# Gram matrix and row sums of the context in the cross-attention kernel: from a split into rounded and residual parts to direct fp32 products, with the loads and synchronisation around them

A Trainium2 kernel in raw Bass, reviewed for correctness before it was run.

## The reference

~~~python
import numpy as np
import jax
import jax.numpy as jnp
def _softmax(x, axis=-1):
    return jax.nn.softmax(x, axis=axis)
def _gelu(x):
    return jax.nn.gelu(x, approximate=True)
def _silu(x):
    return jax.nn.silu(x)
def _sigmoid(x):
    return jax.nn.sigmoid(x)
def _layernorm(x, axis=-1, eps=1e-05):
    m = jnp.mean(x, axis=axis, keepdims=True)
    v = jnp.var(x, axis=axis, keepdims=True)
    return (x - m) / jnp.sqrt(v + eps)
def _scatter_add(tgt, idx, src, axis=0):
    return tgt.at[idx].add(src)
def _segment_sum(src, seg, n):
    return jax.ops.segment_sum(src, seg, n)
kernel_name = 'mk_xattn_seq_d1_seqx_r4_5ea32c'
def setup_inputs(seed: int=0):
    np.random.seed(seed)
    _w = jnp.asarray
    def _rec_inputs():
        import jax
        import jax.numpy as jnp
        _rk = jax.random.key(seed)
        x = -0.000125 + 0.9999 * jax.random.normal(jax.random.fold_in(_rk, 1), (32, 128, 1024), jnp.float32)
        _lenS = 128 - jax.random.randint(jax.random.fold_in(_rk, 7), (32,), 0, max(1, 128 // 4) + 1, jnp.int32)
        _lenS2 = 128 - jax.random.randint(jax.random.fold_in(_rk, 8), (32,), 0, max(1, 128 // 4) + 1, jnp.int32)
        _ctx_4096P = jax.random.normal(jax.random.fold_in(_rk, 11), (32, 16, 1024), jnp.float32)
        _ctx_4096c = jax.random.dirichlet(jax.random.fold_in(_rk, 511), 0.3 * jnp.ones((16,), jnp.float32), (32, 128))
        _ctx_4096t = jnp.einsum('bsk,bkd->bsd', _ctx_4096c, _ctx_4096P)
        _ctx_4096t = _ctx_4096t * jax.lax.rsqrt(jnp.mean(jnp.square(_ctx_4096t)) + 1e-12) * 0.953939
        ctx_4096 = -1.52775e-05 + 0.999936 * (_ctx_4096t + 0.3 * jax.random.normal(jax.random.fold_in(_rk, 611), (32, 128, 1024), jnp.float32))
        return (x, ctx_4096)
    x, ctx_4096 = _rec_inputs()
    def _L0_xattn_setup():
        import jax, jax.numpy as jnp
        import numpy as np
        NUM_HEADS = 8
        EPS = 1e-05
        def _conv1x1(W, b, t):
            return jnp.einsum('oc,bcl->bol', W, t) + b[None, :, None]
        key = jax.random.key(seed)
        ks = jax.random.split(key, 12)
        B, C, E, L = (16, 128, 128, 1024)
        s = lambda k, shape, sc=1.0: jax.random.normal(k, shape, dtype=jnp.float32) * sc
        return {'x': s(ks[0], (B, E, L)), 'y': s(ks[1], (B, C, L)), 'Wq': s(ks[2], (E, C), 0.02), 'bq': jnp.zeros((E,), jnp.float32), 'Wk': s(ks[3], (E, C), 0.02), 'bk': jnp.zeros((E,), jnp.float32), 'Wv': s(ks[4], (E, E), 0.02), 'bv': jnp.zeros((E,), jnp.float32), 'Wo': s(ks[5], (E, E), 0.02), 'bo': jnp.zeros((E,), jnp.float32), 'gn_w': jnp.ones((E,), jnp.float32), 'gn_b': jnp.zeros((E,), jnp.float32)}
    _L0_xattn_all = _L0_xattn_setup()
    _L0_xattn_in = {k: v for k, v in _L0_xattn_all.items() if k in ('Wq', 'bq', 'Wk', 'bk', 'Wv', 'bv', 'Wo', 'bo', 'gn_w', 'gn_b')}
    del _L0_xattn_all
    return {'x': x, 'ctx_4096': ctx_4096, 'L0_xattn_Wq': _L0_xattn_in['Wq'], 'L0_xattn_bq': _L0_xattn_in['bq'], 'L0_xattn_Wk': _L0_xattn_in['Wk'], 'L0_xattn_bk': _L0_xattn_in['bk'], 'L0_xattn_Wv': _L0_xattn_in['Wv'], 'L0_xattn_bv': _L0_xattn_in['bv'], 'L0_xattn_Wo': _L0_xattn_in['Wo'], 'L0_xattn_bo': _L0_xattn_in['bo'], 'L0_xattn_gn_w': _L0_xattn_in['gn_w'], 'L0_xattn_gn_b': _L0_xattn_in['gn_b']}
def reference(x, ctx_4096, L0_xattn_Wq, L0_xattn_bq, L0_xattn_Wk, L0_xattn_bk, L0_xattn_Wv, L0_xattn_bv, L0_xattn_Wo, L0_xattn_bo, L0_xattn_gn_w, L0_xattn_gn_b):
    import jax
    import jax.numpy as jnp
    def _L0_xattn_ref(x, y, Wq, bq, Wk, bk, Wv, bv, Wo, bo, gn_w, gn_b):
        import jax, jax.numpy as jnp
        import numpy as np
        NUM_HEADS = 8
        EPS = 1e-05
        def _conv1x1(W, b, t):
            return jnp.einsum('oc,bcl->bol', W, t) + b[None, :, None]
        B, E, Lx = x.shape
        H = NUM_HEADS
        Dh = E // H
        q = _conv1x1(Wq, bq, y).reshape(B, H, Dh, -1)
        k = _conv1x1(Wk, bk, y).reshape(B, H, Dh, -1)
        v = _conv1x1(Wv, bv, x).reshape(B, H, Dh, Lx)
        scores = jnp.einsum('bhdl,bhel->bhde', q, k) / jnp.sqrt(jnp.float32(E))
        attn = jax.nn.softmax(scores, axis=-1)
        out = jnp.einsum('bhde,bhel->bhdl', attn, v).reshape(B, E, Lx)
        o = _conv1x1(Wo, bo, out) + x
        mu = jnp.mean(o, axis=(1, 2), keepdims=True)
        var = jnp.var(o, axis=(1, 2), keepdims=True)
        o_hat = (o - mu) * jax.lax.rsqrt(var + EPS)
        return o_hat * gn_w[None, :, None] + gn_b[None, :, None]
    x = _L0_xattn_ref(x, ctx_4096, L0_xattn_Wq, L0_xattn_bq, L0_xattn_Wk, L0_xattn_bk, L0_xattn_Wv, L0_xattn_bv, L0_xattn_Wo, L0_xattn_bo, L0_xattn_gn_w, L0_xattn_gn_b)
    return x
_drawn_inputs = setup_inputs
def setup_inputs(seed=0):
    import zlib
    import numpy as np
    out = dict(_drawn_inputs(seed))
    spreads = {'L0_xattn_bq': (0.0, 0.575),
     'L0_xattn_bk': (0.0, 0.575),
     'L0_xattn_bv': (0.0, 0.678),
     'L0_xattn_bo': (0.0, 0.1),
     'L0_xattn_gn_w': (1.0, 0.2),
     'L0_xattn_gn_b': (0.0, 0.1)}
    factors = {'ctx_4096': 4.089, 'L0_xattn_Wq': 2.903, 'L0_xattn_Wk': 2.724}
    for name, (base, spread) in spreads.items():
        noise = np.random.default_rng([zlib.crc32(name.encode()), seed]).standard_normal(out[name].shape)
        drawn = base * np.exp(spread * noise) if base else spread * noise
        out[name] = jnp.asarray(drawn.astype(out[name].dtype))
    for name, factor in factors.items():
        out[name] = (out[name] * factor).astype(out[name].dtype)
    return out
~~~

## The kernel before

This version passed the check below.

~~~python
from contextlib import ExitStack
import concourse.bass as bass
from concourse import mybir
ALU = mybir.AluOpType
ACT = mybir.ActivationFunctionType
F32 = mybir.dt.float32
F32R = mybir.dt.float32r
HEADS = 8
EPS = 1e-5
OFF_HEAD = 1e30
UNROLL = 4
N_CONST = 2
LAGS = 5
GRAM_BEFORE_M = 6
WARM_UP = 12
FILL = 2
def xattn_groupnorm_kernel(nc, x, yT, weights, biases, columns, out):
    B, E, L = x.shape
    C = yT.shape[2]
    P = 128
    assert E == P and C == P and L % (4 * P) == 0 and B % UNROLL == 0
    DH = E // HEADS
    CH = L // P
    HALF = L // 2
    HCH = CH // 2
    HL = 2 * C + 2
    SCALE = float(E) ** -0.5
    with ExitStack() as ctx:
        def sb(name, shape, dt=F32):
            return ctx.enter_context(nc.sbuf_tensor(name, shape, dt))
        def ps(name, shape, dt=F32):
            return ctx.enter_context(nc.psum_tensor(name, shape, dt))
        def sem(name):
            return ctx.enter_context(nc.semaphore(name))
        y_sb = sb("y_sb", [P, UNROLL, CH, C])
        x_sb = sb("x_sb", [P, UNROLL, L])
        out_sb = sb("out_sb", [P, UNROLL, L])
        hl_sb = sb("hl_sb", [P, UNROLL, CH, HL], F32R)
        lsum4 = sb("lsum4", [P, CH // 2, C])
        lsum2 = sb("lsum2", [P, CH // 4, C])
        lsum = sb("lsum", [P, 2, C], F32R)
        b2_sb = sb("b2_sb", [P, C], F32R)
        g_sb = sb("g_sb", [P, C])
        s_sb = sb("s_sb", [P, 1])
        p_sb = sb("p_sb", [P, E])
        sbk_sb = sb("sbk_sb", [P, E])
        sc_sb = sb("sc_sb", [P, E])
        a_sb = sb("a_sb", [P, E])
        r_sb = sb("r_sb", [P, E])
        m_sb = sb("m_sb", [P, 2, E + 1])
        smin = sb("smin", [P, 2])
        zsum = sb("zsum", [P, 2])
        zinv = sb("zinv", [P, 2])
        bn = sb("bn", [P, 2, 2, 6])
        mv = sb("mv", [P, 2, 2])
        mrow = sb("mrow", [P, 2])
        dev = sb("dev", [P, 2])
        vrow = sb("vrow", [P, 2])
        veps = sb("veps", [P, 2])
        rstd = sb("rstd", [P, 2])
        nshift = sb("nshift", [P, 2])
        gain = sb("gain", [P, 2])
        shift = sb("shift", [P, 2])
        w_in = sb("w_in", [P, 4, P])
        wkT, woT, wv = w_in[:, 1, :], w_in[:, 2, :], w_in[:, 3, :]
        wqT = sb("wqT", [P, P])
        ident = sb("ident", [P, P + 1])
        ident_r = sb("ident_r", [P, P], F32R)
        onesn = sb("onesn", [P, P])
        ones_r = sb("ones_r", [P, 2], F32R)
        mask = sb("mask", [P, HEADS, DH])
        rows = sb("rows", [P, 2, E])
        bqB = sb("bqB", [P, E])
        bq_col = sb("bq_col", [P, 1])
        k0 = sb("k0", [P, E])
        cols = sb("cols", [P, 6])
        bkB = rows[:, 1, :]
        bq_raw, bv, bo, gn_w, gn_b = cols[:, 0:1], cols[:, 2:3], cols[:, 3:4], cols[:, 4:5], cols[:, 5:6]
        nhalf = sb("nhalf", [P, 1])
        warm = sb("warm", [P, 1])
        g_ps = ps("g_ps", [P, 512])
        ps_ps = ps("ps_ps", [P, 4, P])
        rm_ps = ps("rm_ps", [P, 512])
        st_ps = ps("st_ps", [P, 512])
        o_ps = ps("o_ps", [P, 2, L])
        p_ps, sc_ps, r_ps, m_ps = ps_ps[:, 0, :], ps_ps[:, 1, :], rm_ps[:, 0:P], rm_ps[:, 256:256 + E + 1]
        mu_ps, var_ps, s_ps = st_ps[:, 0:1], st_ps[:, 8:9], g_ps[:, 2 * C:2 * C + 1]
        y_in = [sem(f"y_in{k}") for k in range(UNROLL)]
        x_in = [sem(f"x_in{k}") for k in range(UNROLL)]
        out_done = [sem(f"out_done{k}") for k in range(UNROLL)]
        w_loaded = sem("w_loaded")
        c_loaded = sem("c_loaded")
        const_pool = sem("const_pool")
        const_dve = sem("const_dve")
        h_ready = sem("h_ready")
        l_ready = sem("l_ready")
        lsum4_ready = sem("lsum4_ready")
        lsum2_ready = sem("lsum2_ready")
        lsum_ready = sem("lsum_ready")
        hl_ready = sem("hl_ready")
        b2_copied = sem("b2_copied")
        g_ready = sem("g_ready")
        g_copied = sem("g_copied")
        s_copied = sem("s_copied")
        p_ready = sem("p_ready")
        p_copied = sem("p_copied")
        sbk_ready = sem("sbk_ready")
        sc_ready = sem("sc_ready")
        smin_ready = sem("smin_ready")
        exp_done = sem("exp_done")
        zinv_ready = sem("zinv_ready")
        a_ready = sem("a_ready")
        r_ready = sem("r_ready")
        r_copied = sem("r_copied")
        m_ready = sem("m_ready")
        m_copied = sem("m_copied")
        o_ready = sem("o_ready")
        bn_done = sem("bn_done")
        mv_ready = sem("mv_ready")
        mrow_ready = sem("mrow_ready")
        mu_ready = sem("mu_ready")
        dev_ready = sem("dev_ready")
        vrow_ready = sem("vrow_ready")
        var_ready = sem("var_ready")
        veps_ready = sem("veps_ready")
        rstd_ready = sem("rstd_ready")
        nshift_ready = sem("nshift_ready")
        gain_ready = sem("gain_ready")
        affine_ready = sem("affine_ready")
        normed = sem("normed")
        normed_dve = sem("normed_dve")
        def has(t, lag):
            return not isinstance(t, int) or 0 <= t - lag < B
        def exists(t, lag):
            return not isinstance(t, int) or t - lag >= 0
        RUSH = B + 2
        LAST = B + LAGS - 1
        def is_step(t, which):
            return isinstance(t, int) and t == which
        def slot_count(t0, k, lag):
            return t0 * (16 // UNROLL) + 16 * ((k - lag) // UNROLL + 1)
        def pipeline(eng, step, begin=0, first=2 * UNROLL, end=B):
            for t in range(begin, first):
                step(t - t % UNROLL, t % UNROLL)
            with eng.Fori(first, end - UNROLL + 1, UNROLL) as t0:
                for k in range(UNROLL):
                    step(t0, k)
            for t in range(end, B + LAGS):
                step(t - t % UNROLL, t % UNROLL)
        def batch(dram, b):
            return dram[bass.ds(b, 1)].rearrange("a p l -> p (a l)")
        def batch_y(b):
            return yT[bass.ds(b, 1)].rearrange("a (p j) c -> p (a j c)", p=P)
        def y_slot(k):
            return y_sb[:, k, :, :].rearrange("p j c -> p (j c)")
        block = ctx.enter_context(nc.Block())
        @block.sync
        def _(sp):
            for k in range(UNROLL):
                sp.dma_start(y_slot(k), batch_y(k)).then_inc(y_in[k], 16)
            def step(t0, k):
                t = t0 + k
                if has(t + UNROLL - 1, 0) and exists(t, 1):
                    ky = (k - 1) % UNROLL
                    sp.wait_ge(l_ready, t * 2)
                    sp.dma_start(y_slot(ky), batch_y(t + UNROLL - 1)).then_inc(y_in[ky], 16)
                if has(t, 0):
                    if exists(t, 4):
                        sp.wait_ge(o_ready, (t - (UNROLL - 1)) * 2)
                    sp.dma_start(x_sb[:, k, :], batch(x, t)).then_inc(x_in[k], 16)
                if is_step(t, LAST):
                    ko = (k - 5) % UNROLL
                    for half, done in ((0, normed), (1, normed_dve)):
                        part = slice(half * HALF, (half + 1) * HALF)
                        sp.wait_ge(done, B if half == 0 else 1)
                        sp.dma_start(batch(out, B - 1)[:, part], out_sb[:, ko, part]).then_inc(out_done[ko], 16)
                elif has(t, 5):
                    ko = (k - 5) % UNROLL
                    sp.wait_ge(normed, t - 4)
                    sp.dma_start(batch(out, t - 5), out_sb[:, ko, :]).then_inc(out_done[ko], 16)
            pipeline(sp, step, end=B - UNROLL)
            for k in range(UNROLL):
                sp.wait_ge(out_done[k], 16 * (B // UNROLL + (k == (B - 1) % UNROLL)))
        @block.gpsimd
        def _(pool):
            nc.gpsimd.memset(nhalf[:, :], -0.5).then_inc(const_pool, 1)
            nc.gpsimd.memset(ident[:, 0:P], 0.0).then_inc(const_pool, 1)
            nc.gpsimd.memset(mask[:, :, :], 0.0).then_inc(const_pool, 1)
            pool.wait_ge(const_pool, 3)
            nc.gpsimd.affine_select(out=ident[:, 0:P], in_=ident[:, 0:P], compare_op=ALU.not_equal, fill=1.0,
                                    base=0, pattern=[[-1, P]], channel_multiplier=1).then_inc(const_pool, 1)
            nc.gpsimd.affine_select(out=mask[:, :, :], in_=mask[:, :, :], compare_op=ALU.is_ge, fill=OFF_HEAD,
                                    base=0, pattern=[[-DH, HEADS], [0, DH]], channel_multiplier=1).then_inc(const_pool, 1)
            pool.wait_ge(const_pool, 5)
            nc.gpsimd.affine_select(out=mask[:, :, :], in_=mask[:, :, :], compare_op=ALU.is_ge, fill=OFF_HEAD,
                                    base=DH - 1, pattern=[[DH, HEADS], [0, DH]], channel_multiplier=-1).then_inc(const_pool, 1)
            def step(t0, k):
                t = t0 + k
                h = k % 2
                h1 = 1 - h
                if is_step(t, 5):
                    pool.wait_ge(c_loaded, 16 * N_CONST)
                if has(t, 5):
                    pool.wait_ge(dev_ready, t - 4)
                    nc.gpsimd.tensor_tensor(nshift[:, h1:h1 + 1], dev[:, h1:h1 + 1], mv[:, h1, 0:1],
                                            ALU.subtract).then_inc(nshift_ready, 1)
                    pool.wait_ge(veps_ready, t - 4)
                    nc.gpsimd.tensor_tensor(rstd[:, h1:h1 + 1], veps[:, h1:h1 + 1], nhalf[:, :], ALU.pow).then_inc(rstd_ready, 1)
                    pool.wait_ge(rstd_ready, t - 4)
                    nc.gpsimd.tensor_tensor(gain[:, h1:h1 + 1], rstd[:, h1:h1 + 1], gn_w, ALU.mult).then_inc(gain_ready, 1)
                    pool.wait_ge(c_loaded, 16 * N_CONST)
                    pool.wait_ge(nshift_ready, t - 4)
                    pool.wait_ge(gain_ready, t - 4)
                    nc.gpsimd.tensor_scalar(shift[:, h1:h1 + 1], nshift[:, h1:h1 + 1], gain[:, h1:h1 + 1], gn_b,
                                            ALU.mult, ALU.add).then_inc(affine_ready, 1)
                if has(t, 1):
                    low = hl_sb[:, (k - 1) % UNROLL, :, C:2 * C].bitcast(F32)
                    pool.wait_ge(l_ready, t * 2)
                    if exists(t, 2):
                        pool.wait_ge(lsum2_ready, t - 1)
                    nc.gpsimd.tensor_tensor(lsum4[:, :, :], low[:, 0:HCH, :], low[:, HCH:CH, :],
                                            ALU.add).then_inc(lsum4_ready, 1)
                    pool.wait_ge(lsum4_ready, t)
                    if exists(t, 2):
                        pool.wait_ge(lsum_ready, t - 1)
                    nc.gpsimd.tensor_tensor(lsum2[:, :, :], lsum4[:, 0:HCH // 2, :], lsum4[:, HCH // 2:HCH, :],
                                            ALU.add).then_inc(lsum2_ready, 1)
                    pool.wait_ge(lsum2_ready, t)
                    if exists(t, 3):
                        pool.wait_ge(g_ready, t - 2)
                    nc.gpsimd.tensor_tensor(lsum[:, h1, :], lsum2[:, 0, :], lsum2[:, 1, :], ALU.add).then_inc(lsum_ready, 1)
            pipeline(pool, step)
        @block.scalar
        def _(act):
            act.wait_ge(const_pool, 1)
            nc.scalar.activation(warm[:, :], nhalf[:, :], ACT.Exp)
            act.dma_start(cols[:, :], columns).then_inc(c_loaded, 16)
            act.dma_start(rows[:, :, :].rearrange("p v e -> p (v e)"),
                          biases.rearrange("(a v) e -> a (v e)", a=1).broadcast_to([P, 2 * E])).then_inc(c_loaded, 16)
            act.dma_start(w_in[:, :, :].rearrange("p w c -> p (w c)"), weights).then_inc(w_loaded, 16)
            def step(t0, k):
                t = t0 + k
                h = k % 2
                h1 = 1 - h
                if has(t, 3):
                    act.wait_ge(smin_ready, t - 2)
                    nc.scalar.activation(a_sb[:, :], sc_sb[:, :], ACT.Exp, bias=smin[:, h1:h1 + 1], scale=-1.0,
                                         accum_out=zsum[:, h1:h1 + 1]).then_inc(exp_done, 1)
                def round_half(half):
                    chunks = slice(half * HCH, (half + 1) * HCH)
                    nc.scalar.copy(hl_sb[:, k, chunks, 0:C], y_sb[:, k, chunks, :]).then_inc(h_ready, 1)
                if has(t, 0):
                    act.wait_ge(y_in[k], slot_count(t0, k, 0))
                    if exists(t, 4):
                        act.wait_ge(g_ready, t - 3)
                    round_half(0)
                if has(t, 3):
                    act.wait_ge(zinv_ready, t - 2)
                    nc.scalar.mul(a_sb[:, :], a_sb[:, :], zinv[:, h1:h1 + 1]).then_inc(a_ready, 1)
                if has(t, 2):
                    if is_step(t, 2):
                        act.wait_ge(c_loaded, 16 * N_CONST)
                    act.wait_ge(s_copied, t - 1)
                    nc.scalar.mul(sbk_sb[:, :], bkB, s_sb[:, :]).then_inc(sbk_ready, 1)
                if has(t, 3):
                    act.wait_ge(r_ready, t - 2)
                    nc.scalar.copy(r_sb[:, :], r_ps).then_inc(r_copied, 1)
                if has(t, 5):
                    ko = (k - 5) % UNROLL
                    act.wait_ge(affine_ready, t - 4)
                    if exists(t, 9):
                        act.wait_ge(out_done[ko], slot_count(t0, k, 9))
                    part = slice(0, HALF if is_step(t, LAST) else L)
                    nc.scalar.activation(out_sb[:, ko, part], o_ps[:, h1, part], ACT.Identity,
                                         bias=shift[:, h1:h1 + 1], scale=gain[:, h1:h1 + 1]).then_inc(normed, 1)
                ahead = is_step(t, 0) or is_step(t, 1)
                if ahead:
                    round_half(1)
                if has(t, 1):
                    act.wait_ge(hl_ready, t)
                    nc.scalar.copy(b2_sb[:, :], g_ps[:, C:2 * C]).then_inc(b2_copied, 1)
                if has(t, 0) and not ahead:
                    round_half(1)
            pipeline(act, step, first=3 * UNROLL)
        @block.vector
        def _(dve):
            nc.vector.memset(onesn[:, :], 1.0 / E).then_inc(const_dve, 1)
            nc.vector.memset(ones_r[:, :].bitcast(F32), 1.0).then_inc(const_dve, 1)
            nc.vector.memset(hl_sb[:, :, :, 2 * C:HL].bitcast(F32), 1.0).then_inc(const_dve, 1)
            dve.wait_ge(const_pool, 6)
            nc.vector.tensor_copy(ident_r[:, :], ident[:, 0:P]).then_inc(const_dve, 1)
            def value(v):
                return v if isinstance(v, int) else dve.to_reg(v)
            def step(t0, k):
                t = t0 + k
                h = k % 2
                h1 = 1 - h
                def folded_matrix():
                    dve.wait_ge(m_ready, t - 2)
                    nc.vector.tensor_tensor(m_sb[:, h1, :], m_ps, ident[:, :], ALU.add).then_inc(m_copied, 1)
                if has(t, 5):
                    dve.wait_ge(mu_ready, t - 4)
                    nc.vector.tensor_tensor(dev[:, h1:h1 + 1], mrow[:, h1:h1 + 1], mu_ps, ALU.subtract).then_inc(dev_ready, 1)
                    dve.wait_ge(dev_ready, t - 4)
                    nc.vector.scalar_tensor_tensor(out=vrow[:, h1:h1 + 1], in0=dev[:, h1:h1 + 1], scalar=dev[:, h1:h1 + 1],
                                                   in1=mv[:, h1, 1:2], op0=ALU.mult, op1=ALU.add).then_inc(vrow_ready, 1)
                if has(t, 3):
                    done = value(t - 2)
                    dve.wait_ge(const_dve, 9)
                    dve.wait_ge(sc_ready, done)
                    nc.vector.tensor_tensor_reduce(out=sc_sb[:, :], in0=sc_ps, in1=k0[:, :], scale=1.0,
                                                   scalar=3e38, op0=ALU.add, op1=ALU.min,
                                                   accum_out=smin[:, h1:h1 + 1]).then_inc(smin_ready, 1)
                def rest_half(b, half):
                    ky = (k + b) % UNROLL
                    chunks = slice(half * HCH, (half + 1) * HCH)
                    dve.wait_ge(h_ready, (t + b) * 2 + 1 + half)
                    nc.vector.tensor_tensor(hl_sb[:, ky, chunks, C:2 * C], y_sb[:, ky, chunks, :],
                                            hl_sb[:, ky, chunks, 0:C].bitcast(F32), ALU.subtract).then_inc(l_ready, 1)
                if has(t, 1):
                    rest_half(-1, 1)
                if is_step(t, 2):
                    dve.wait_ge(w_loaded, 16)
                    nc.vector.tensor_scalar(wqT[:, :], w_in[:, 0, :], -SCALE, None, ALU.mult).then_inc(const_dve, 1)
                def inverse_sums():
                    dve.wait_ge(exp_done, t - 2)
                    nc.vector.reciprocal(zinv[:, h1:h1 + 1], zsum[:, h1:h1 + 1]).then_inc(zinv_ready, 1)
                def variance():
                    dve.wait_ge(var_ready, t - 4)
                    nc.vector.tensor_scalar(veps[:, h1:h1 + 1], var_ps, EPS, None, ALU.add).then_inc(veps_ready, 1)
                def gram():
                    dve.wait_ge(g_ready, t - 1)
                    nc.vector.tensor_tensor(g_sb[:, :], g_ps[:, 0:C], b2_sb[:, :].bitcast(F32), ALU.add).then_inc(g_copied, 1)
                    nc.vector.tensor_copy(s_sb[:, :], s_ps).then_inc(s_copied, 1)
                def statistics():
                    dve.wait_ge(o_ready, (t - 4) * 2 + 1)
                    nc.vector.bn_stats(bn[:, h, 0, :], o_ps[:, h, 0:HALF])
                    if is_step(t, RUSH):
                        folded_matrix()
                    dve.wait_ge(o_ready, (t - 3) * 2)
                    nc.vector.bn_stats(bn[:, h, 1, :], o_ps[:, h, HALF:L]).then_inc(bn_done, 1)
                def query_product():
                    dve.wait_ge(s_copied, t - 1)
                    dve.wait_ge(p_ready, t - 1)
                    nc.vector.scalar_tensor_tensor(out=p_sb[:, :], in0=bqB[:, :], scalar=s_sb[:, :],
                                                   in1=p_ps, op0=ALU.mult, op1=ALU.add).then_inc(p_copied, 1)
                if has(t, 5) and is_step(t, RUSH):
                    variance()
                if has(t, 3):
                    inverse_sums()
                if has(t, 5) and not is_step(t, RUSH) and not is_step(t, RUSH + 1):
                    variance()
                if has(t, 2):
                    gram()
                if has(t, 4):
                    statistics()
                if is_step(t, RUSH + 1):
                    variance()
                if has(t, 2):
                    query_product()
                if has(t, 4):
                    done = value(t - 3)
                    dve.wait_ge(c_loaded, 16 * N_CONST)
                    dve.wait_ge(bn_done, done)
                    nc.vector.bn_aggr(mv[:, h, :], bn[:, h, :, :].rearrange("p a b -> p (a b)")).then_inc(mv_ready, 1)
                    dve.wait_ge(mv_ready, t - 3)
                    nc.vector.tensor_tensor(mrow[:, h:h + 1], m_sb[:, h, E:E + 1], mv[:, h, 0:1],
                                            ALU.add).then_inc(mrow_ready, 1)
                if has(t, 3) and not is_step(t, RUSH):
                    folded_matrix()
                if has(t, 0):
                    rest_half(0, 0)
                if is_step(t, LAST):
                    ko = (k - 5) % UNROLL
                    dve.wait_ge(affine_ready, B)
                    dve.wait_ge(out_done[ko], slot_count(t0, k, 9))
                    nc.vector.tensor_scalar(out_sb[:, ko, HALF:L], o_ps[:, h1, HALF:L], gain[:, h1:h1 + 1],
                                            shift[:, h1:h1 + 1], ALU.mult, ALU.add).then_inc(normed_dve, 1)
            step(0, 0)
            step(0, 1)
            dve.wait_ge(c_loaded, 16 * N_CONST)
            nc.vector.tensor_scalar(bqB[:, :], rows[:, 0, :], -SCALE, None, ALU.mult).then_inc(const_dve, 1)
            nc.vector.tensor_scalar(bq_col[:, :], bq_raw, -SCALE * L, None, ALU.mult).then_inc(const_dve, 1)
            nc.vector.tensor_copy(ident[:, P:P + 1], bo).then_inc(const_dve, 1)
            dve.wait_ge(const_dve, 7)
            nc.vector.scalar_tensor_tensor(out=k0[:, :], in0=bkB, scalar=bq_col[:, :],
                                           in1=mask[:, :, :].rearrange("p h d -> p (h d)"),
                                           op0=ALU.mult, op1=ALU.add).then_inc(const_dve, 1)
            pipeline(dve, step, begin=2)
        @block.tensor
        def _(pe):
            def product(dst, lhsT, rhs, start=True, stop=True, **more):
                return nc.tensor.matmul(dst, lhsT, rhs, start=start, stop=stop, **more)
            def keep_busy(count):
                for _ in range(count):
                    product(o_ps[:, 1, 0:P], onesn[:, :], onesn[:, :])
            pe.wait_ge(const_dve, 1)
            keep_busy(WARM_UP)
            pe.wait_ge(const_dve, 4)
            def step(t0, k):
                t = t0 + k
                h = k % 2
                h1 = 1 - h
                def products_of_x(half):
                    cols_of = slice(half * HALF, (half + 1) * HALF)
                    product(o_ps[:, h, cols_of], m_sb[:, h, 0:E], x_sb[:, k, cols_of]).then_inc(o_ready, 1)
                def variance():
                    pe.wait_ge(vrow_ready, t - 4)
                    product(var_ps, onesn[:, :], vrow[:, h1:h1 + 1]).then_inc(var_ready, 1)
                def query_product():
                    if is_step(t, 2):
                        pe.wait_ge(w_loaded, 16)
                        pe.wait_ge(c_loaded, 16 * N_CONST)
                        pe.wait_ge(const_dve, 9)
                    pe.wait_ge(g_copied, t - 1)
                    if exists(t, 3):
                        pe.wait_ge(smin_ready, t - 2)
                    product(p_ps, g_sb[:, :], wqT[:, :]).then_inc(p_ready, 1)
                def softmax_product():
                    pe.wait_ge(a_ready, t - 2)
                    if exists(t, 4):
                        pe.wait_ge(m_copied, t - 3)
                    product(r_ps, a_sb[:, :], woT).then_inc(r_ready, 1)
                def mean(b):
                    pe.wait_ge(mrow_ready, t + b + 1)
                    if exists(t, 1 - b):
                        pe.wait_ge(veps_ready, t + b)
                    row = (h + b) % 2
                    product(mu_ps, onesn[:, :], mrow[:, row:row + 1]).then_inc(mu_ready, 1)
                if has(t, 5) and is_step(t, RUSH):
                    variance()
                if has(t, 4):
                    pe.wait_ge(m_copied, t - 3)
                    pe.wait_ge(x_in[k], slot_count(t0, k, 4))
                    if exists(t, 6):
                        pe.wait_ge(normed, t - 5)
                    products_of_x(0)
                if is_step(t, RUSH + 1):
                    mean(-5)
                elif has(t, 5) and not is_step(t, RUSH):
                    variance()
                if has(t, 2):
                    pe.wait_ge(b2_copied, t - 1)
                    product(g_ps[:, 0:C], b2_sb[:, :], ident_r[:, :], start=False, skip_group_check=True)
                    if is_step(t, 2):
                        keep_busy(FILL)
                    pe.wait_ge(lsum_ready, t - 1)
                    product(g_ps[:, 2 * C:HL], lsum[:, h, :], ones_r[:, :], start=False,
                            skip_group_check=True).then_inc(g_ready, 1)
                if is_step(t, 2):
                    keep_busy(FILL)
                if has(t, 3) and is_step(t, RUSH):
                    softmax_product()
                if has(t, 4):
                    products_of_x(1)
                if is_step(t, RUSH + 1):
                    variance()
                if has(t, 2):
                    query_product()
                if has(t, 3) and not is_step(t, RUSH):
                    softmax_product()
                def gram_products(chunks):
                    kg = (k - 1) % UNROLL
                    for c in chunks:
                        mm = product(g_ps[:, 0:HL], hl_sb[:, kg, c, 0:C], hl_sb[:, kg, c, :],
                                     start=(c == 0), stop=(c == CH - 1))
                    return mm
                if has(t, 1):
                    pe.wait_ge(l_ready, t * 2)
                    if exists(t, 2):
                        pe.wait_ge(s_copied, t - 1)
                    gram_products(range(0, GRAM_BEFORE_M))
                if has(t, 3):
                    pe.wait_ge(r_copied, t - 2)
                    product(m_ps[:, 0:E], wv, r_sb[:, :])
                    product(m_ps[:, E:E + 1], r_sb[:, :], bv).then_inc(m_ready, 1)
                if has(t, 1):
                    gram_products(range(GRAM_BEFORE_M, CH)).then_inc(hl_ready, 1)
                if is_step(t, 1):
                    keep_busy(FILL)
                if has(t, 4) and not is_step(t, RUSH):
                    mean(-4)
                if has(t, 2):
                    pe.wait_ge(p_copied, t - 1)
                    pe.wait_ge(sbk_ready, t - 1)
                    product(sc_ps, p_sb[:, :], wkT, stop=False)
                    product(sc_ps, wqT[:, :], sbk_sb[:, :], start=False).then_inc(sc_ready, 1)
            pipeline(pe, step)
_INS = ['x', 'ctx', 'weights', 'biases', 'columns']
_OUTS = [((32, 128, 1024), 'float32')]
def kernel(x, ctx_4096, L0_xattn_Wq, L0_xattn_bq, L0_xattn_Wk, L0_xattn_bk, L0_xattn_Wv, L0_xattn_bv,
           L0_xattn_Wo, L0_xattn_bo, L0_xattn_gn_w, L0_xattn_gn_b):
    import numpy as _np
    import concourse.bacc as _bacc
    from concourse import mybir as _mybir
    from concourse.bass_utils import run_bass_kernel_spmd as _run
    Wq, Wk, Wv, Wo = (_np.asarray(w) for w in (L0_xattn_Wq, L0_xattn_Wk, L0_xattn_Wv, L0_xattn_Wo))
    laid_out = {
        "x": _np.asarray(x),
        "ctx": _np.swapaxes(_np.asarray(ctx_4096), 1, 2),
        "weights": _np.concatenate([Wq.T, Wk.T, Wo.T, Wv], axis=1),
        "biases": _np.stack([_np.asarray(v) for v in (L0_xattn_bq, L0_xattn_bk)]),
        "columns": _np.stack([_np.asarray(v) for v in (L0_xattn_bq, L0_xattn_bk, L0_xattn_bv, L0_xattn_bo,
                                                       L0_xattn_gn_w, L0_xattn_gn_b)], axis=1),
    }
    nc = _bacc.Bacc("TRN2", target_bir_lowering=False, num_devices=1)
    arrays, args = {}, []
    for name in _INS:
        a = _np.ascontiguousarray(laid_out[name])
        arrays[f"in_{name}_dram"] = a
        args.append(nc.dram_tensor(f"in_{name}_dram", a.shape, _mybir.dt.from_np(a.dtype), kind="ExternalInput").ap())
    for i, (shape, dtype) in enumerate(_OUTS):
        dt = _mybir.dt.from_np(_np.dtype(dtype))
        args.append(nc.dram_tensor(f"out_{i}_dram", shape, dt, kind="ExternalOutput").ap())
    xattn_groupnorm_kernel(nc, *args)
    r = _run(nc, [arrays], core_ids=[0])
    got = tuple(r.results[0][f"out_{i}_dram"] for i in range(len(_OUTS)))
    return got[0]
~~~

## The change

The Gram matrix of each context batch is now computed by eight accumulating fp32 matmuls straight from the loaded `y_sb` chunks. It no longer rounds to float32r, forms a residual, and adds two correction products. A column of ones next to each chunk's 128 columns makes the same matmuls deliver the row sums in `g_ps[:, C]`. The rounding copies on ScalarE, the residuals on VectorE, the partial sums on GpSimd and their seven semaphores disappear. The tensor engine then waits for the y load itself, and the last Gram matmul raises `g_ready`.

~~~diff
--- before.py
+++ after.py
@@ -3,16 +3,15 @@
 from concourse import mybir
 ALU = mybir.AluOpType
 ACT = mybir.ActivationFunctionType
 F32 = mybir.dt.float32
-F32R = mybir.dt.float32r
 HEADS = 8
 EPS = 1e-5
 OFF_HEAD = 1e30
 UNROLL = 4
 N_CONST = 2
 LAGS = 5
-GRAM_BEFORE_M = 6
+GRAM_BEFORE_M = 5
 WARM_UP = 12
 FILL = 2
 def xattn_groupnorm_kernel(nc, x, yT, weights, biases, columns, out):
     B, E, L = x.shape
@@ -22,25 +21,20 @@
     DH = E // HEADS
     CH = L // P
     HALF = L // 2
     HCH = CH // 2
-    HL = 2 * C + 2
+    YW = C + 2
     SCALE = float(E) ** -0.5
     with ExitStack() as ctx:
         def sb(name, shape, dt=F32):
             return ctx.enter_context(nc.sbuf_tensor(name, shape, dt))
         def ps(name, shape, dt=F32):
             return ctx.enter_context(nc.psum_tensor(name, shape, dt))
         def sem(name):
             return ctx.enter_context(nc.semaphore(name))
-        y_sb = sb("y_sb", [P, UNROLL, CH, C])
+        y_sb = sb("y_sb", [P, UNROLL, CH, YW])
         x_sb = sb("x_sb", [P, UNROLL, L])
         out_sb = sb("out_sb", [P, UNROLL, L])
-        hl_sb = sb("hl_sb", [P, UNROLL, CH, HL], F32R)
-        lsum4 = sb("lsum4", [P, CH // 2, C])
-        lsum2 = sb("lsum2", [P, CH // 4, C])
-        lsum = sb("lsum", [P, 2, C], F32R)
-        b2_sb = sb("b2_sb", [P, C], F32R)
         g_sb = sb("g_sb", [P, C])
         s_sb = sb("s_sb", [P, 1])
         p_sb = sb("p_sb", [P, E])
         sbk_sb = sb("sbk_sb", [P, E])
@@ -64,11 +58,9 @@
         w_in = sb("w_in", [P, 4, P])
         wkT, woT, wv = w_in[:, 1, :], w_in[:, 2, :], w_in[:, 3, :]
         wqT = sb("wqT", [P, P])
         ident = sb("ident", [P, P + 1])
-        ident_r = sb("ident_r", [P, P], F32R)
         onesn = sb("onesn", [P, P])
-        ones_r = sb("ones_r", [P, 2], F32R)
         mask = sb("mask", [P, HEADS, DH])
         rows = sb("rows", [P, 2, E])
         bqB = sb("bqB", [P, E])
         bq_col = sb("bq_col", [P, 1])
@@ -83,23 +75,16 @@
         rm_ps = ps("rm_ps", [P, 512])
         st_ps = ps("st_ps", [P, 512])
         o_ps = ps("o_ps", [P, 2, L])
         p_ps, sc_ps, r_ps, m_ps = ps_ps[:, 0, :], ps_ps[:, 1, :], rm_ps[:, 0:P], rm_ps[:, 256:256 + E + 1]
-        mu_ps, var_ps, s_ps = st_ps[:, 0:1], st_ps[:, 8:9], g_ps[:, 2 * C:2 * C + 1]
+        mu_ps, var_ps, s_ps = st_ps[:, 0:1], st_ps[:, 8:9], g_ps[:, C:C + 1]
         y_in = [sem(f"y_in{k}") for k in range(UNROLL)]
         x_in = [sem(f"x_in{k}") for k in range(UNROLL)]
         out_done = [sem(f"out_done{k}") for k in range(UNROLL)]
         w_loaded = sem("w_loaded")
         c_loaded = sem("c_loaded")
         const_pool = sem("const_pool")
         const_dve = sem("const_dve")
-        h_ready = sem("h_ready")
-        l_ready = sem("l_ready")
-        lsum4_ready = sem("lsum4_ready")
-        lsum2_ready = sem("lsum2_ready")
-        lsum_ready = sem("lsum_ready")
-        hl_ready = sem("hl_ready")
-        b2_copied = sem("b2_copied")
         g_ready = sem("g_ready")
         g_copied = sem("g_copied")
         s_copied = sem("s_copied")
         p_ready = sem("p_ready")
@@ -149,11 +134,11 @@
                 step(t - t % UNROLL, t % UNROLL)
         def batch(dram, b):
             return dram[bass.ds(b, 1)].rearrange("a p l -> p (a l)")
         def batch_y(b):
-            return yT[bass.ds(b, 1)].rearrange("a (p j) c -> p (a j c)", p=P)
+            return yT[bass.ds(b, 1)].rearrange("a (p j) c -> p (a j) c", p=P)
         def y_slot(k):
-            return y_sb[:, k, :, :].rearrange("p j c -> p (j c)")
+            return y_sb[:, k, :, 0:C]
         block = ctx.enter_context(nc.Block())
         @block.sync
         def _(sp):
             for k in range(UNROLL):
@@ -161,9 +146,9 @@
             def step(t0, k):
                 t = t0 + k
                 if has(t + UNROLL - 1, 0) and exists(t, 1):
                     ky = (k - 1) % UNROLL
-                    sp.wait_ge(l_ready, t * 2)
+                    sp.wait_ge(g_ready, t)
                     sp.dma_start(y_slot(ky), batch_y(t + UNROLL - 1)).then_inc(y_in[ky], 16)
                 if has(t, 0):
                     if exists(t, 4):
                         sp.wait_ge(o_ready, (t - (UNROLL - 1)) * 2)
@@ -212,24 +197,8 @@
                     pool.wait_ge(nshift_ready, t - 4)
                     pool.wait_ge(gain_ready, t - 4)
                     nc.gpsimd.tensor_scalar(shift[:, h1:h1 + 1], nshift[:, h1:h1 + 1], gain[:, h1:h1 + 1], gn_b,
                                             ALU.mult, ALU.add).then_inc(affine_ready, 1)
-                if has(t, 1):
-                    low = hl_sb[:, (k - 1) % UNROLL, :, C:2 * C].bitcast(F32)
-                    pool.wait_ge(l_ready, t * 2)
-                    if exists(t, 2):
-                        pool.wait_ge(lsum2_ready, t - 1)
-                    nc.gpsimd.tensor_tensor(lsum4[:, :, :], low[:, 0:HCH, :], low[:, HCH:CH, :],
-                                            ALU.add).then_inc(lsum4_ready, 1)
-                    pool.wait_ge(lsum4_ready, t)
-                    if exists(t, 2):
-                        pool.wait_ge(lsum_ready, t - 1)
-                    nc.gpsimd.tensor_tensor(lsum2[:, :, :], lsum4[:, 0:HCH // 2, :], lsum4[:, HCH // 2:HCH, :],
-                                            ALU.add).then_inc(lsum2_ready, 1)
-                    pool.wait_ge(lsum2_ready, t)
-                    if exists(t, 3):
-                        pool.wait_ge(g_ready, t - 2)
-                    nc.gpsimd.tensor_tensor(lsum[:, h1, :], lsum2[:, 0, :], lsum2[:, 1, :], ALU.add).then_inc(lsum_ready, 1)
             pipeline(pool, step)
         @block.scalar
         def _(act):
             act.wait_ge(const_pool, 1)
@@ -245,16 +214,8 @@
                 if has(t, 3):
                     act.wait_ge(smin_ready, t - 2)
                     nc.scalar.activation(a_sb[:, :], sc_sb[:, :], ACT.Exp, bias=smin[:, h1:h1 + 1], scale=-1.0,
                                          accum_out=zsum[:, h1:h1 + 1]).then_inc(exp_done, 1)
-                def round_half(half):
-                    chunks = slice(half * HCH, (half + 1) * HCH)
-                    nc.scalar.copy(hl_sb[:, k, chunks, 0:C], y_sb[:, k, chunks, :]).then_inc(h_ready, 1)
-                if has(t, 0):
-                    act.wait_ge(y_in[k], slot_count(t0, k, 0))
-                    if exists(t, 4):
-                        act.wait_ge(g_ready, t - 3)
-                    round_half(0)
                 if has(t, 3):
                     act.wait_ge(zinv_ready, t - 2)
                     nc.scalar.mul(a_sb[:, :], a_sb[:, :], zinv[:, h1:h1 + 1]).then_inc(a_ready, 1)
                 if has(t, 2):
@@ -272,24 +233,13 @@
                         act.wait_ge(out_done[ko], slot_count(t0, k, 9))
                     part = slice(0, HALF if is_step(t, LAST) else L)
                     nc.scalar.activation(out_sb[:, ko, part], o_ps[:, h1, part], ACT.Identity,
                                          bias=shift[:, h1:h1 + 1], scale=gain[:, h1:h1 + 1]).then_inc(normed, 1)
-                ahead = is_step(t, 0) or is_step(t, 1)
-                if ahead:
-                    round_half(1)
-                if has(t, 1):
-                    act.wait_ge(hl_ready, t)
-                    nc.scalar.copy(b2_sb[:, :], g_ps[:, C:2 * C]).then_inc(b2_copied, 1)
-                if has(t, 0) and not ahead:
-                    round_half(1)
             pipeline(act, step, first=3 * UNROLL)
         @block.vector
         def _(dve):
             nc.vector.memset(onesn[:, :], 1.0 / E).then_inc(const_dve, 1)
-            nc.vector.memset(ones_r[:, :].bitcast(F32), 1.0).then_inc(const_dve, 1)
-            nc.vector.memset(hl_sb[:, :, :, 2 * C:HL].bitcast(F32), 1.0).then_inc(const_dve, 1)
-            dve.wait_ge(const_pool, 6)
-            nc.vector.tensor_copy(ident_r[:, :], ident[:, 0:P]).then_inc(const_dve, 1)
+            nc.vector.memset(y_sb[:, :, :, C:YW], 1.0).then_inc(const_dve, 1)
             def value(v):
                 return v if isinstance(v, int) else dve.to_reg(v)
             def step(t0, k):
                 t = t0 + k
@@ -305,21 +255,13 @@
                     nc.vector.scalar_tensor_tensor(out=vrow[:, h1:h1 + 1], in0=dev[:, h1:h1 + 1], scalar=dev[:, h1:h1 + 1],
                                                    in1=mv[:, h1, 1:2], op0=ALU.mult, op1=ALU.add).then_inc(vrow_ready, 1)
                 if has(t, 3):
                     done = value(t - 2)
-                    dve.wait_ge(const_dve, 9)
+                    dve.wait_ge(const_dve, 7)
                     dve.wait_ge(sc_ready, done)
                     nc.vector.tensor_tensor_reduce(out=sc_sb[:, :], in0=sc_ps, in1=k0[:, :], scale=1.0,
                                                    scalar=3e38, op0=ALU.add, op1=ALU.min,
                                                    accum_out=smin[:, h1:h1 + 1]).then_inc(smin_ready, 1)
-                def rest_half(b, half):
-                    ky = (k + b) % UNROLL
-                    chunks = slice(half * HCH, (half + 1) * HCH)
-                    dve.wait_ge(h_ready, (t + b) * 2 + 1 + half)
-                    nc.vector.tensor_tensor(hl_sb[:, ky, chunks, C:2 * C], y_sb[:, ky, chunks, :],
-                                            hl_sb[:, ky, chunks, 0:C].bitcast(F32), ALU.subtract).then_inc(l_ready, 1)
-                if has(t, 1):
-                    rest_half(-1, 1)
                 if is_step(t, 2):
                     dve.wait_ge(w_loaded, 16)
                     nc.vector.tensor_scalar(wqT[:, :], w_in[:, 0, :], -SCALE, None, ALU.mult).then_inc(const_dve, 1)
                 def inverse_sums():
@@ -329,9 +271,9 @@
                     dve.wait_ge(var_ready, t - 4)
                     nc.vector.tensor_scalar(veps[:, h1:h1 + 1], var_ps, EPS, None, ALU.add).then_inc(veps_ready, 1)
                 def gram():
                     dve.wait_ge(g_ready, t - 1)
-                    nc.vector.tensor_tensor(g_sb[:, :], g_ps[:, 0:C], b2_sb[:, :].bitcast(F32), ALU.add).then_inc(g_copied, 1)
+                    nc.vector.tensor_copy(g_sb[:, :], g_ps[:, 0:C]).then_inc(g_copied, 1)
                     nc.vector.tensor_copy(s_sb[:, :], s_ps).then_inc(s_copied, 1)
                 def statistics():
                     dve.wait_ge(o_ready, (t - 4) * 2 + 1)
                     nc.vector.bn_stats(bn[:, h, 0, :], o_ps[:, h, 0:HALF])
@@ -367,23 +309,20 @@
                     nc.vector.tensor_tensor(mrow[:, h:h + 1], m_sb[:, h, E:E + 1], mv[:, h, 0:1],
                                             ALU.add).then_inc(mrow_ready, 1)
                 if has(t, 3) and not is_step(t, RUSH):
                     folded_matrix()
-                if has(t, 0):
-                    rest_half(0, 0)
                 if is_step(t, LAST):
                     ko = (k - 5) % UNROLL
                     dve.wait_ge(affine_ready, B)
                     dve.wait_ge(out_done[ko], slot_count(t0, k, 9))
                     nc.vector.tensor_scalar(out_sb[:, ko, HALF:L], o_ps[:, h1, HALF:L], gain[:, h1:h1 + 1],
                                             shift[:, h1:h1 + 1], ALU.mult, ALU.add).then_inc(normed_dve, 1)
-            step(0, 0)
-            step(0, 1)
+            dve.wait_ge(const_pool, 6)
             dve.wait_ge(c_loaded, 16 * N_CONST)
             nc.vector.tensor_scalar(bqB[:, :], rows[:, 0, :], -SCALE, None, ALU.mult).then_inc(const_dve, 1)
             nc.vector.tensor_scalar(bq_col[:, :], bq_raw, -SCALE * L, None, ALU.mult).then_inc(const_dve, 1)
             nc.vector.tensor_copy(ident[:, P:P + 1], bo).then_inc(const_dve, 1)
-            dve.wait_ge(const_dve, 7)
+            dve.wait_ge(const_dve, 5)
             nc.vector.scalar_tensor_tensor(out=k0[:, :], in0=bkB, scalar=bq_col[:, :],
                                            in1=mask[:, :, :].rearrange("p h d -> p (h d)"),
                                            op0=ALU.mult, op1=ALU.add).then_inc(const_dve, 1)
             pipeline(dve, step, begin=2)
@@ -395,9 +334,9 @@
                 for _ in range(count):
                     product(o_ps[:, 1, 0:P], onesn[:, :], onesn[:, :])
             pe.wait_ge(const_dve, 1)
             keep_busy(WARM_UP)
-            pe.wait_ge(const_dve, 4)
+            pe.wait_ge(const_dve, 2)
             def step(t0, k):
                 t = t0 + k
                 h = k % 2
                 h1 = 1 - h
@@ -410,9 +349,9 @@
                 def query_product():
                     if is_step(t, 2):
                         pe.wait_ge(w_loaded, 16)
                         pe.wait_ge(c_loaded, 16 * N_CONST)
-                        pe.wait_ge(const_dve, 9)
+                        pe.wait_ge(const_dve, 7)
                     pe.wait_ge(g_copied, t - 1)
                     if exists(t, 3):
                         pe.wait_ge(smin_ready, t - 2)
                     product(p_ps, g_sb[:, :], wqT[:, :]).then_inc(p_ready, 1)
@@ -438,16 +377,8 @@
                 if is_step(t, RUSH + 1):
                     mean(-5)
                 elif has(t, 5) and not is_step(t, RUSH):
                     variance()
-                if has(t, 2):
-                    pe.wait_ge(b2_copied, t - 1)
-                    product(g_ps[:, 0:C], b2_sb[:, :], ident_r[:, :], start=False, skip_group_check=True)
-                    if is_step(t, 2):
-                        keep_busy(FILL)
-                    pe.wait_ge(lsum_ready, t - 1)
-                    product(g_ps[:, 2 * C:HL], lsum[:, h, :], ones_r[:, :], start=False,
-                            skip_group_check=True).then_inc(g_ready, 1)
                 if is_step(t, 2):
                     keep_busy(FILL)
                 if has(t, 3) and is_step(t, RUSH):
                     softmax_product()
@@ -461,22 +392,22 @@
                     softmax_product()
                 def gram_products(chunks):
                     kg = (k - 1) % UNROLL
                     for c in chunks:
-                        mm = product(g_ps[:, 0:HL], hl_sb[:, kg, c, 0:C], hl_sb[:, kg, c, :],
+                        mm = product(g_ps[:, 0:C + 1], y_sb[:, kg, c, 0:C], y_sb[:, kg, c, 0:C + 1],
                                      start=(c == 0), stop=(c == CH - 1))
                     return mm
                 if has(t, 1):
-                    pe.wait_ge(l_ready, t * 2)
+                    pe.wait_ge(y_in[(k - 1) % UNROLL], slot_count(t0, k, 1))
                     if exists(t, 2):
                         pe.wait_ge(s_copied, t - 1)
                     gram_products(range(0, GRAM_BEFORE_M))
                 if has(t, 3):
                     pe.wait_ge(r_copied, t - 2)
                     product(m_ps[:, 0:E], wv, r_sb[:, :])
                     product(m_ps[:, E:E + 1], r_sb[:, :], bv).then_inc(m_ready, 1)
                 if has(t, 1):
-                    gram_products(range(GRAM_BEFORE_M, CH)).then_inc(hl_ready, 1)
+                    gram_products(range(GRAM_BEFORE_M, CH)).then_inc(g_ready, 1)
                 if is_step(t, 1):
                     keep_busy(FILL)
                 if has(t, 4) and not is_step(t, RUSH):
                     mean(-4)
~~~

## The check

The check is the build for the chip, then a run in the instruction-level simulator with its race detector on. The run must end, and the outputs must be finite and agree with the reference within bounds. The ways it can end:

A. it passes
B. a data race: two accesses to the same memory (SBUF, PSUM or DRAM) that nothing orders, a PSUM bank conflict among them
C. a semaphore race: a wait that different increments can meet, or an increment or clear that is not ordered with a wait and can change what the wait sees
D. deadlock or hang: instructions wait on each other for ever, whether the build finds the cycle, the simulator stops, or the run times out
E. NaN or inf turns up in an output or on the way
F. wrong values: finite, but they differ from the reference by more than the check allows
G. a read of memory that was never written or still holds another tile's data, or an access out of bounds
H. the build refuses the kernel: no space, an operand or instruction that the hardware rules do not allow, or a check of the builder such as low-precision accumulation
I. the chip stops the program with an error

## The review, before the run

**y_sb, load against matmul.** The sync engine loads batch t+3 into slot (t-1)%4 after `sp.wait_ge(g_ready, t)`. `g_ready` rises once per PE step from t=1, on the last Gram matmul of batch t-1. The value t therefore means that slot (t-1)%4 has been read completely.

PE waits `y_in[(k - 1) % UNROLL]` for `slot_count(t0, k, 1)`:
- t=1 gives 0+16=16 on slot 0.
- t=4 gives 16+0=16 on slot 3, which is batch 3.
- t=5 gives 16+16=32 on slot 0, which is batch 4.
- t=32 gives 128 on slot 3, the eighth load, which is batch 31.

SP's loop covers t=8..27 and the tail t=28 loads batch 31. No second load on a `y_in` semaphore can start before PE has passed its wait, because `g_ready` follows that wait.

**The ones column.** DVE writes `y_sb[:, :, :, C:YW]` and the DMAs write columns `0:C`. These are interleaved but disjoint, and nothing orders the memset with the first four loads. The old version had the same pattern between the `hl_sb` memset and ScalarE's copy and passed, though there neither side was a DMA. PE waits `const_dve` 2 before the first Gram read. Column C+1 is written and never read.

**const_dve counts.** `onesn` 1, ones column 2, `bqB` 3, `bq_col` 4, `ident` column 5, `k0` 6, `wqT` 7. The waits for 2, 5 and 7 match. `const_pool` 6 is still awaited before `mask` is read.

**g_ps.** DVE reads at step t after `g_ready` t-1, raised on the last Gram matmul of PE step t-1. PE rewrites the bank only after `g_copied` t-1 (in `query_product`) and `s_copied` t-1. No correction product lies between, so there is no bank conflict. The group opens with `start=(c == 0)`; the interleaved `m_ps` products use another bank.

**Orderings that the removed semaphores also carried.** `b2_copied` used to hold DVE's next write of `s_sb` behind ScalarE's `sbk_sb` multiply. The remaining chain is `sbk_ready` → PE's `sc_ps` product → `sc_ready` t-2, which DVE awaits at the top of step t before `gram()`. At t=3 that is `sc_ready` 1, which needs `sbk_ready` 1. The same wait protects `g_sb`, `p_sb` and `sbk_sb`. `a_sb` is covered through `smin_ready`. Pool's two-slot `gain`, `shift`, `nshift` and the DVE-written `mv` are held by PE's `normed` wait, through `o_ready` and the statistics.

**Deadlock.** PE step t needs batch t-1, loaded at SP step t-4, which needs `g_ready` t-4. SP now runs later than with `l_ready`, but batch t of x is needed only at PE step t+4. Stores of batch t-9 happen at SP step t-4, before ScalarE step t needs the slot. DVE steps 0 and 1 held only `rest_half`, so `begin=2` loses nothing. The `RUSH` and `LAST` steps contain no changed Gram work.

**Shapes and rules.** `batch_y` gives [128, 8, 128] and `y_slot` gives [128, 8, 128] with 520-byte pitch and 512-byte runs. Output is 129 fp32 columns, within the one-bank limit in the Trainium skill's PSUM page. `y_sb` takes 16,640 bytes per partition. No removed name is still referenced.

**Numerics.** Chunk j of partition p is row 8p+j in both operands, so eight products sum all 1024 rows. The direct fp32 product includes the residual-by-residual term that the split dropped. `s_ps` at column C is the plain sum.

**Least trust.** The unordered interleaving of the ones memset with the first four y loads. It is safe unless the detector widens a strided DMA destination to its bounding range.

A 91%, B 3%, C 1%, D 1%, E 0.5%, F 1%, G 0.5%, H 1.5%, I 0.5%

Forecast: A

## The result

The version passed the check. It also gave the right result on a Trainium2 chip.

## Why

No earlier try and no run with a part left out is shown. The pass decides the outcome; the reasons below are read from the code, and each slip named is not run.

**y_sb reused by the loads.** At step t the sync engine waits `sp.wait_ge(g_ready, t)` and refills slot (t-1)%4. The tensor engine raises `g_ready` once per step from t=1, on the last matmul of `gram_products(range(GRAM_BEFORE_M, CH))`. The count t therefore means that batch t-1 has been read in full. Had the increment been put on the last of the first five chunks, the load could have overwritten chunks 5 to 7 while they were still to be read.

**y_sb filled before it is read.** The tensor engine now waits on the load itself, with `slot_count(t0, k, 1)`. The values are 16 at t=1, 16 on slot 3 at t=4, 32 on slot 0 at t=5 and 128 on slot 3 at t=32. The refill of a slot follows `g_ready`, which follows that wait, so two loads never feed one semaphore at once.

**The ones column.** `y_slot` returns `y_sb[:, k, :, 0:C]`, so no refill touches column C, and one memset serves all 32 batches. The memset and the first loads write interleaved but disjoint bytes, and the detector accepted them. A load that also wrote column C would have destroyed the ones.

**s_sb without `b2_copied`.** ScalarE reads `s_sb` at step 2 for batch 0, and VectorE overwrites it at step 3. The order is `sbk_ready` 1, then the tensor engine's `sc_ps` products of step 2, then `sc_ready` 1. VectorE awaits that value near the top of step 3 in `dve.wait_ge(sc_ready, done)`, before `gram()`. Had `gram()` stood above that wait, only `g_ready` 2 would have held it. In tensor-engine step 2 that increment comes before the wait on `sbk_ready`, so the overwrite would have been unordered with ScalarE's read.

**g_ps.** The first Gram matmul of step t overwrites the bank only after `g_copied` t-1 and `s_copied` t-1. The group has the bank to itself: the `m_ps` products that run between chunks 4 and 5 write to `rm_ps`. By the Trainium skill's PSUM page, an opening matmul clears the written-bits of its whole bank over the quadrants it writes. An opening product placed in `g_ps` there could have made later chunks overwrite the sum.

**Constants.** `const_dve` now ends at 7: `onesn`, the ones column, `bqB`, `bq_col`, the `ident` column, `k0`, `wqT`. The waits were lowered to 2, 5 and 7. A wait left at 9 could never have been met.

**Numbers.** The old form kept rounded-by-rounded and both mixed products and dropped residual-by-residual. Eight fp32 products now give the whole Gram matrix, and column C gives the plain sum.

The evidence does not settle how far the outputs lay from the bounds, nor whether the new version is faster.

## On a chip

A simulator pass alone leaves open how the first y loads and the ones memset land side by side on silicon; here the chip also gave the right result. Each load run is 128 fp32 values, 512 bytes, and the Trainium skill's DMA page names read-modify-write for transfers below 512 bytes, so a kernel with a narrower C, which the assert `C == P` excludes here, would deserve a fresh look (not run). This rests on that page, the code and the stated chip result; no timing is shown.

## The review in hindsight

The forecast was right. The deciding step was the paragraph on "Orderings that the removed semaphores also carried": it asked what `b2_copied` had protected besides its own buffer. It then found the replacement chain through `sbk_ready` and `sc_ready`, with the count at t=3. The `y_in` and `const_dve` counts closed the other two likely faults.

Two statements there are looser than the code. "The same wait protects `g_sb`, `p_sb` and `sbk_sb`" is only indirect for `sbk_sb`, which ScalarE writes: ScalarE reaches `sc_ready` through its wait on `smin_ready`. "`a_sb` is covered through `smin_ready`" passes over the nearer order, ScalarE's own `act.wait_ge(r_ready, t - 2)` in the previous step. Neither changes the conclusion.

The place named as least trusted, the interleaved memset and loads, was a fair choice. The lines alone show disjoint bytes, and only the run could show how the detector treats them.

## What to carry to other kernels

When a change deletes semaphores together with the work they guarded, list every buffer each one also protected by transitivity, and find the remaining chain with real counts at the first trip where it matters. Recount every shared constant semaphore from its first increment, because a threshold above the new total can never be met. When a freed-slot signal moves to another instruction, check that it does not come before the last reader. A constant kept inside a reloaded buffer lasts only if every reload leaves its columns alone.
